# A change to a kernel

A Trainium2 kernel in raw Bass. Each change is traced through the code before it is run; then its result is given, and at the end why.

## The inputs

From the reference program:

~~~python
kernel_name = 'mk_gnn_ffn_d2_gnn_r32_c33bc7'
~~~

The reference program's inputs, by name, type and shape:

~~~text
x: float32 [3125, 256]
src: int32 [50000]
dst: int32 [50000]
edge_attr_2: float32 [50000, 2]
edge_type_16: int32 [50000]
edge_weight: float32 [50000]
L0_gnn_W_forward: float32 [64, 256]
L0_gnn_W_reverse: float32 [64, 256]
L0_gnn_attn_forward: float32 [1, 4, 64]
L0_ffn_router_w1: float32 [256, 128]
L0_ffn_router_b1: float32 [128]
L0_ffn_router_w2: float32 [128, 6]
L0_ffn_router_b2: float32 [6]
L0_ffn_expert_w1: float32 [6, 256, 256]
L0_ffn_expert_b1: float32 [6, 256]
L0_ffn_expert_w2: float32 [6, 256, 256]
L0_ffn_expert_b2: float32 [6, 256]
L0_ffn_expert_w3: float32 [6, 256, 256]
L0_ffn_expert_b3: float32 [6, 256]
L1_gnn_basis1: float32 [8, 256, 256]
L1_gnn_att1: float32 [16, 8]
L1_gnn_root1: float32 [256, 256]
L1_gnn_bias1: float32 [256]
L1_gnn_ln1_g: float32 [256]
L1_gnn_ln1_b: float32 [256]
L1_gnn_basis2: float32 [8, 256, 256]
L1_gnn_att2: float32 [16, 8]
L1_gnn_root2: float32 [256, 256]
L1_gnn_bias2: float32 [256]
L1_gnn_ln2_g: float32 [256]
L1_gnn_ln2_b: float32 [256]
L1_ffn_router_w: float32 [32, 256]
L1_ffn_router_b: float32 [32]
L1_ffn_W1: float32 [32, 256, 64]
L1_ffn_b1: float32 [32, 64]
L1_ffn_W2: float32 [32, 64, 256]
L1_ffn_b2: float32 [32, 256]
~~~

## The kernel

This version passes the check below. Parts that the changes do not touch are left out, as marked.

~~~python
from contextlib import ExitStack
import concourse.bass as bass
from concourse import mybir
ALU = mybir.AluOpType
ACT = mybir.ActivationFunctionType
AX = mybir.AxisListType
F32 = mybir.dt.float32
BF16 = mybir.dt.bfloat16
I32 = mybir.dt.int32
U32 = mybir.dt.uint32
I16 = mybir.dt.int16
P = 128
N = 3125
NT = 25
G = 5
NG = NT // G
GN = G * P
HB = GN // 2
D = 256
E = 50000
ET = (E + P - 1) // P
U = 4
GT = (ET + U - 1) // U
ETP = GT * U
NOWHERE = 4096
HEADS = 4
F = 64
C0 = F + HEADS
T0W = 2 * C0
MW = F + 1 + HEADS
S0W = HEADS * (F + 1) + 1
R = 16
B = 8
X0 = 6
# ... lines 35 to 39 left out
class Steps:
    def __init__(self, eng, sem):
        self.eng, self.sem = eng, sem
        self.before, self.n, self.turn, self.per_turn = 0, 0, None, 0
    def enter(self, turn, per_turn):
        self.before += self.n
        self.turn, self.per_turn, self.n = turn, per_turn, 0
    def leave(self, turns):
        assert self.n == self.per_turn, f"steps a turn: {self.n}"
        self.before += turns * self.per_turn
        self.turn, self.n = None, 0
    def step(self, ins):
        ins.then_inc(self.sem, 1)
        self.n += 1
        if self.turn is None:
            self.eng.wait_ge(self.sem, self.before + self.n)
        else:
            self.eng.wait_ge(self.sem, self.turn * self.per_turn + (self.before + self.n))
            self.eng.nop(nofuse=True)
def hold(eng, sem, value):
    eng.wait_ge(sem, value)
    eng.nop(nofuse=True)
def build(nc, a, out, STOP=99):
    ctx = ExitStack()
    with ctx:
        def sb(name, shape, dt=F32):
            return ctx.enter_context(nc.sbuf_tensor(name, shape, dt))
        def sem(name):
            return ctx.enter_context(nc.semaphore(name))
# ... lines 69 to 71 left out
        x_res = sb("x_res", [P, NT, D])
        region_a = sb("region_a", [P, 9216])
        region_b = sb("region_b", [P, 4096])
        region_m = sb("region_m", [P, GT * U * MW])
# ... lines 76 to 82 left out
        onehot = sb("onehot", [P, U, P])
# ... lines 84 to 104 left out
        att_cur = sb("att_cur", [P, B])
# ... lines 106 to 117 left out
        h_res = region_a[:, 0:NT * D].rearrange("p (t d) -> p t d", d=D)
        rows_bc = region_a[:, 6656:6656 + 6 * D].rearrange("p (l c d) -> p l c d", l=2, c=3)
        root = region_a[:, 8192:8192 + 4 * D].rearrange("p (l k d) -> p l k d", l=2, k=2)
        negmask = region_a[0:X1, 0:1024].bitcast(BF16)
        ohT = region_a[0:X1, 1024:1024 + GN]
        ohTb = region_a[0:X1, 1664:1664 + GN // 2].bitcast(BF16)
        xb2 = region_a[0:X1, 2048:2048 + D]
        rwT = region_a[:, 2304:2304 + 2 * X1].rearrange("p (k n) -> p k n", k=2)
        rb = region_a[:, 2368:2368 + X1]
        xb1 = region_a[:, 2400:2400 + M1]
        outs = region_a[:, 2432:2432 + G * D].rearrange("p (t d) -> p t d", d=D)
        dir_e = region_b[:, 0:2 * ETP].rearrange("p (t c) -> p t c", c=2)
        rev = region_b[:, 800:800 + U * C0].rearrange("p (j c) -> p j c", c=C0)
        rhs0 = region_b[:, 1072:1072 + U * (S0W + 1)].rearrange("p (j c) -> p j c", c=S0W + 1)
        t0s = region_b[:, 1072:1072 + G * T0W].rearrange("p (j c) -> p j c", c=T0W)
        dstT = region_b[:, 2120:2120 + 512].bitcast(I32).rearrange("p (j c) -> p j c", c=P)
# ... lines 134 to 140 stand in the diff
        at = 16384
# ... lines 142 to 148 stand in the diff
        at += 2 * GN
        xn5 = region_m[:, at:at + G * D].rearrange("p (t d) -> p t d", d=D)
        at += G * D
        xT5 = region_m[:, at:at + 2 * GN].rearrange("p (k n) -> p k n", k=2)
        at += 2 * GN
        rw1 = region_m[:, at:at + 2 * P].rearrange("p (k n) -> p k n", k=2)
        assert at + 2 * P <= GT * U * MW
        xw1 = region_m[:, 0:4096].rearrange("p (k n) -> p k n", k=2)
        xw2 = region_m[:, 4096:8192].rearrange("p (m n) -> p m n", m=M1)
        hmT = region_m[:, 8192:8192 + M1 * GN].rearrange("p (m n) -> p m n", m=M1)
        bank = [ctx.enter_context(nc.psum_tensor(f"bank{i}", [P, 512], F32)) for i in range(8)]
        meta_loaded, x_loaded, gatw_loaded, ident_loaded = map(sem, (
            "meta_loaded", "x_loaded", "gatw_loaded", "ident_loaded"))
        ffn0_loaded, small0_loaded, basis_loaded, rows_loaded, ffn1_loaded = map(sem, (
            "ffn0_loaded", "small0_loaded", "basis_loaded", "rows_loaded", "ffn1_loaded"))
        consts_done, bounds_ready, bounds_max, ranges_done, relidx_done = map(sem, (
            "consts_done", "bounds_ready", "bounds_max", "ranges_done", "relidx_done"))
        attw_done, wcat_done = map(sem, ("attw_done", "wcat_done"))
        var_ready, std_ready, xn_ready, turned, xT_ready = map(sem, (
            "var_ready", "std_ready", "xn_ready", "turned", "xT_ready"))
        t_product, t_staged, t_stored = map(sem, ("t_product", "t_staged", "t_stored"))
# ... lines 170 to 176 stand in the diff
        wrel_done = sem("wrel_done")
        rw1_loaded = sem("rw1_loaded")
        r_rootx, r_based, r_even, r_odd, r_evenout, r_oddout = [
            [sem(f"{n}{l}") for l in range(2)] for n in (
                "r_rootx", "r_based", "r_even", "r_odd", "r_evenout", "r_oddout")]
        r_stored = [[sem(f"r_stored{l}_{c}") for c in range(4)] for l in range(2)]
        e_ready, e_summed, e_read, e_var, e_std, e_posted = [
            [sem(f"{n}{l}") for l in range(2)] for n in (
                "e_ready", "e_summed", "e_read", "e_var", "e_std", "e_posted")]
        got = [[sem(f"got{l}_{j}") for j in range(U)] for l in range(3)]
        used = [[sem(f"used{l}_{j}") for j in range(U)] for l in range(3)]
        x_logits, x_oh, x_ohturned, x_ohT, x_h, x_hT, x_o, x_oread, x_stored = map(sem, (
            "x_logits", "x_oh", "x_ohturned", "x_ohT", "x_h", "x_hT", "x_o", "x_oread", "x_stored"))
        dve_step, pool_step = map(sem, ("dve_step", "pool_step"))
        x_d = a["x"].rearrange("(t p) d -> p t d", p=P)
        gat_rows = gat_table.rearrange("(t p) c -> p t c", p=P)
        rel_rows = [rel_table[l].rearrange("(t p r) d -> p t (r d)", p=P, r=R) for l in range(2)]
        out_rows = out.rearrange("(t p) d -> p t d", p=P)
        small_loads = 6 + 2 * X0
        def walk(eng, t):
            return (eng.value_load(ranges[0:1, 0, bass.ds(t, 1)], min_val=0, max_val=ET),
                    eng.value_load(ranges[0:1, 1, bass.ds(t, 1)], min_val=U, max_val=GT * U),
                    eng.value_load(ranges[0:1, 2, bass.ds(t, 1)], min_val=0, max_val=NT * GT * U))
# ... lines 200 to 203 left out
        def _(sp):
            def load(dst, src, done):
                sp.dma_start(dst, src).then_inc(done, 16)
            sp.nop().then_inc(t_stored, 16)
            for l in range(2):
# ... lines 209 to 221 stand in the diff
            load(onehot[0:F, 2:4, :], a["wr"].rearrange("f (k n) -> f k n", k=2), gatw_loaded)
            load(ring[0:F, 0, 0:HEADS], a["attn_T"], gatw_loaded)
            load(ident[:, :], a["ident"], ident_loaded)
            for e in range(X0):
                for w, name in enumerate(("ew1", "ew2", "ew3")):
                    load(ew[e][w], a[name][e].rearrange("(k p) n -> p k n", p=P), ffn0_loaded)
            load(rb1[:, :], a["rb1"].rearrange("(p o) -> p o", o=1), small0_loaded)
            load(rw2[:, :], a["rw2"], small0_loaded)
            load(rb2[:, :], a["rb2"].partition_broadcast(P), small0_loaded)
            for e in range(X0):
                load(eb1[:, e, :], a["eb1T"][:, e, :], small0_loaded)
                load(eb2[:, e, :], a["eb2T"][:, e, :], small0_loaded)
            load(eb3[:, :], a["eb3"], small0_loaded)
# ... lines 235 to 249 stand in the diff
                    load(root[:, l, :, :], a[f"root{l}"].rearrange("(k p) n -> p k n", p=P), rows_loaded)
            def store_rel(l):
                with sp.Fori(0, NT) as t:
                    for c in range(4):
                        sp.wait_ge(r_evenout[l], t * 4 + (c + 3))
                        sp.wait_ge(r_oddout[l], t * 4 + (c + 3))
                        sp.dma_start(rel_rows[l][:, bass.ds(t, 1), c * 1024:(c + 1) * 1024],
                                     stage[:, c * 1024:(c + 1) * 1024].unsqueeze(1)).then_inc(r_stored[l][c], 16)
# ... lines 258 to 261 left out
            if STOP >= 8:
                sp.wait_ge(r_based[1], NT + 1)
                load(xw1, a["xw1"].rearrange("(k p) n -> p k n", p=P), ffn1_loaded)
                load(xw2, a["xw2"].rearrange("(m p) n -> p m n", p=P), ffn1_loaded)
# ... lines 266 to 270 left out
                with sp.Fori(0, NG) as g:
                    sp.wait_ge(x_oread, g * 3 + 4)
                    sp.dma_start(out_rows[:, bass.ds(g * G, G), :], outs).then_inc(x_stored, 16)
                sp.wait_ge(x_stored, 16 * (NG + 1))
            else:
                last = {1: (s0_read, NT + 1), 3: (f_oread, NG * 21 + 1), 4: (r_based[0], NT + 1),
                        5: (e_posted[0], NT), 6: (r_based[1], NT + 1), 7: (e_posted[1], NT)}[STOP]
                sp.wait_ge(last[0], last[1])
                sp.wait_ge(small0_loaded, small_loads * 16)
                sp.wait_ge(ffn0_loaded, X0 * 3 * 16)
                srct = {4: base, 5: h_res, 6: base}
                sp.dma_start(out_rows, srct[STOP] if STOP in srct else x_res[:, :, :]).then_inc(x_stored, 16)
                sp.wait_ge(x_stored, 32)
        @block.gpsimd
        def _(pool):
# ... lines 286 to 293 left out
            pool.partition_all_reduce(xT5[:, 0, 0:2 * NT], xT5[:, 1, 0:2 * NT], P,
                                      bass.bass_isa.ReduceOp.max).then_inc(bounds_max, 1)
            def gather(l, j, table, width):
                pool.indirect_dma_start(
                    out=ring[:, j, 0:width], out_offset=None, in_=table,
                    in_offset=bass.IndirectOffsetOnAxis(ap=idx4[:, j:j + 1], axis=0)).then_inc(got[l][j], 16)
            pool.wait_ge(meta_loaded, 6 * 16)
            pool.wait_ge(t_stored, 16 * (NG + 1))
            with pool.Fori(0, GT) as i:
# ... lines 303 to 306 left out
            pool.partition_all_reduce(gmx[:, :], mx[:, :], P, bass.bass_isa.ReduceOp.max).then_inc(gmax_ready, 1)
            if STOP >= 3:
                pool.wait_ge(small0_loaded, small_loads * 16)
                steps = Steps(pool, pool_step)
                for l in range(2):
                    pool.wait_ge(basis_loaded, 16 * (l + 1))
# ... lines 313 to 326 stand in the diff
            for l in range(2):
                if STOP >= 5 + 2 * l:
# ... lines 329 to 331 left out
                    with pool.Fori(0, NT) as t:
                        lo, cnt, q0 = walk(pool, t)
                        with pool.Fori(0, cnt, U) as r:
                            for j in range(U):
                                hold(pool, e_ready[l], q0 + r + (j + 1))
                                gather(l, j, rel_table[l], D)
        @block.scalar
        def _(act):
# ... lines 340 to 347 stand in the diff
                hold(act, var_ready, k + 1)
                act.activation(std[:, :], veps[:, :], ACT.Sqrt).then_inc(std_ready, 1)
            def copy_turned(k):
                hold(act, turned, k + 2)
                act.activation(xT5[:, 0, 0:512], bank[0][:, :], ACT.Copy)
                act.activation(xT5[:, 1, 0:512], bank[2][:, :], ACT.Copy)
                act.activation(xT5[:, :, 512:GN], bank[1][:, 0:256].rearrange("p (k n) -> p k n", k=2),
                               ACT.Copy).then_inc(xT_ready, 1)
            with act.Fori(0, NG) as g:
                std_group(g)
                copy_turned(g)
            act.wait_ge(meta_loaded, 6 * 16)
            with act.Fori(0, GT) as i:
                d4 = dir_e[:, bass.ds(i * U, U), :]
                for j in range(U):
                    hold(act, got[2][j], (i + 1) * 16)
                    act.activation(rev[:, j, :], ring[:, j, C0:T0W], ACT.Copy,
                                   scale=d4[:, j, 1:2]).then_inc(g0_rev, 1)
            act.wait_ge(exp_in, 1)
# ... lines 367 to 372 stand in the diff
                            for nb in range(2):
                                hold(act, f_h1, g * (X0 * 4) + (e * 4 + m * 2 + nb + 1))
                                act.activation(h1T[:, e % 2, m, nb * HB:(nb + 1) * HB], bank[nb][:, 0:HB],
                                               ACT.Relu, bias=eb1[:, e, m:m + 1]).then_inc(f_h1T, 1)
                    def h2_out(e):
                        for m in range(2):
                            for nb in range(2):
# ... lines 380 to 387 stand in the diff
                                       bias=rb1[:, 0:1]).then_inc(f_rhT, 1)
                    h1_out(0)
# ... lines 390 to 396 left out
                    act.activation(wT[:, 0:512], bank[6][0:X0, :], ACT.Copy)
                    act.activation(wT[:, 512:GN], bank[7][0:X0, 0:P], ACT.Copy).then_inc(f_wT, 1)
# ... lines 399 to 416 stand in the diff
                    act.activation(std[:, 0:1], veps[:, 0:1], ACT.Sqrt).then_inc(e_std[l], 1)
            for l in range(2):
                if STOP >= 4 + 2 * l:
                    rel_groups(l)
                if STOP >= 5 + 2 * l:
                    seg_std(l)
# ... lines 423 to 430 stand in the diff
                    act.activation(ohT[:, 0:512], bank[3][0:X1, :], ACT.Copy)
                    act.activation(ohT[:, 512:GN], bank[1][0:X1, 256:384], ACT.Copy).then_inc(x_ohT, 1)
                    for m in range(M1):
                        for nb in range(2):
                            u = m * 2 + nb
                            hold(act, x_h, g * (2 * M1) + (u + 1))
                            act.activation(hmT[:, m, nb * HB:(nb + 1) * HB], bank[4 + u % 3][:, 0:HB], ACT.Relu,
# ... lines 438 to 451 stand in the diff
            pe.wait_ge(gatw_loaded, 5 * 16)
            for d in range(2):
                for k in range(2):
                    last = pe.matmul(bank[5][:, (d * 2 + k) * HEADS:(d * 2 + k + 1) * HEADS],
                                     onehot[0:F, 2 * d + k, :], ring[0:F, 0, 0:HEADS], start=True, stop=True)
            last.then_inc(attw_done, 1)
            pe.wait_ge(ident_loaded, 16)
# ... lines 459 to 464 stand in the diff
                            last = pe.matmul(bank[3 + half][:, i * T0W:(i + 1) * T0W],
# ... lines 466 to 470 left out
            with pe.Fori(0, NT) as t:
                lo, cnt, q0 = walk(pe, t)
# ... lines 473 to 487 stand in the diff
                            for nb in range(2):
# ... lines 489 to 495 left out
                    def h2_product(e):
                        hold(pe, f_h1T, g * (X0 * 4) + (e * 4 + 4))
                        for m in range(2):
                            for nb in range(2):
                                u = e * 4 + m * 2 + nb
                                if u >= 2:
                                    hold(pe, f_h2T, g * (X0 * 4) + (u - 1))
# ... lines 503 to 507 left out
                    def o_unit(e, pair, product):
                        u = (e + 1) * 3 + pair
                        hold(pe, f_oread, g * 21 + (max(u - 1, 0) + 1))
                        for i, j in enumerate(range(2 * pair, min(2 * pair + 2, G))):
                            last = product(bank[4 + u % 2][:, i * D:(i + 1) * D], j)
                        last.then_inc(f_o, 1)
                    def o_product(e):
                        hold(pe, f_h2T, g * (X0 * 4) + (e * 4 + 4))
                        def product(o, j):
                            for k in range(2):
                                last = pe.matmul(o, h2T[:, e % 2, k, j * P:(j + 1) * P], ew[e][2][:, k, :],
                                                 start=(k == 0), stop=(k == 1))
# ... lines 520 to 526 stand in the diff
                                             start=(k == 0), stop=(k == 1))
                        last.then_inc(f_rh, 1)
# ... lines 529 to 546 left out
                    for e in range(2, X0):
                        h1_product(e)
# ... lines 549 to 559 stand in the diff
                        for k in range(2):
                            last = pe.matmul(bank[3][:, 0:D], xT5[:, k, j * P:(j + 1) * P], root[:, l, k, :],
                                             start=(k == 0), stop=(k == 1))
                        last.then_inc(r_rootx[l], 1)
                        for c in range(4):
                            for half, (out_of, done) in enumerate(((r_evenout[l], r_even[l]),
                                                                   (r_oddout[l], r_odd[l]))):
                                hold(pe, out_of, g * (4 * G) + (j * 4 + c + 1))
                                for k in range(2):
                                    col = c * 1024 + half * 512
                                    last = pe.matmul(bank[4 + 2 * (c % 2) + half][:, :],
# ... lines 571 to 576 stand in the diff
                    hold(pe, e_read[l], t + 1)
                    zero_product(bank[0], D, True)
                    with pe.Fori(0, cnt, U) as r:
                        for j in range(U):
                            hold(pe, e_ready[l], q0 + r + (j + 1))
                            hold(pe, got[l][j], ((q0 + r) // U) * 16 + 16)
                            pe.matmul(bank[0][:, 0:D], onehot[:, j, :], ring[:, j, :], start=False, stop=False,
                                      skip_group_check=True).then_inc(used[l][j], 1)
# ... lines 585 to 592 stand in the diff
                    edge_sums(l)
# ... lines 594 to 600 stand in the diff
                            last = pe.matmul(bank[7][:, j * X1:(j + 1) * X1], xT5[:, k, j * P:(j + 1) * P],
                                             rwT[:, k, :], start=(k == 0), stop=(k == 1))
# ... lines 603 to 622 left out
                    for pair in range(3):
                        if pair == 2:
                            hold(pe, x_oread, g * 3 + 2)
                        for i, j in enumerate(range(2 * pair, min(2 * pair + 2, G))):
                            o = bank[3 + 4 * (pair % 2)][:, i * D:(i + 1) * D]
# ... lines 628 to 631 left out
                        last.then_inc(x_o, 1)
        @block.vector
# ... lines 634 to 644 stand in the diff
                steps.step(last)
                for j in range(G):
                    last = v.bn_aggr(mv[:, j, :], stats[:, j, :])
                steps.step(last)
# ... lines 649 to 654 stand in the diff
                last.then_inc(xn_ready, 1)
            v.wait_ge(meta_loaded, 6 * 16)
# ... lines 657 to 664 left out
            first = iota_n[:, :].rearrange("p (n q) -> p n q", q=P)[:, :, 0:1].broadcast_to([P, NT, 4])
            def row(x):
                return x.unsqueeze(1).broadcast_to([P, NT, 4])
# ... lines 668 to 693 left out
            while d < NT:
                steps.step(v.tensor_copy(sums[1 - cur][:, 0:d], sums[cur][:, 0:d]))
                steps.step(v.tensor_tensor(sums[1 - cur][:, d:NT], sums[cur][:, d:NT], sums[cur][:, 0:NT - d],
                                           ALU.add))
# ... lines 698 to 701 left out
            v.scalar_tensor_tensor(rel_idx[:, :], src_idx[:, 0:ETP], float(R), et_i, ALU.mult, ALU.add)
# ... lines 703 to 705 left out
            for d in range(2):
                for k in range(2):
                    last = v.tensor_copy(wcat[:, k, d * C0 + F:(d + 1) * C0],
# ... lines 709 to 717 stand in the diff
                    .then_inc(t_staged, 1)
# ... lines 719 to 725 stand in the diff
            v.wait_ge(wcat_done, 1)
            for j in range(U):
                v.tensor_copy(idx4[:, j:j + 1], src_idx[:, j:j + 1]).then_inc(used[2][j], 1)
            with v.Fori(0, GT) as i:
                next4 = src_idx[:, bass.ds(i * U + U, U)]
                m4 = msg[:, bass.ds(i * U, U), :]
                d4 = dir_e[:, bass.ds(i * U, U), :]
                for j in range(U):
                    hold(v, g0_rev, i * U + (j + 1))
                    v.scalar_tensor_tensor(m4[:, j, 0:F], ring[:, j, 0:F], d4[:, j, 0:1], rev[:, j, 0:F],
                                           ALU.mult, ALU.add)
                    v.scalar_tensor_tensor(m4[:, j, F + 1:MW], ring[:, j, F:C0], d4[:, j, 0:1], rev[:, j, F:C0],
                                           ALU.mult, ALU.add)
# ... lines 739 to 741 left out
            scores = msg[:, :, F + 1:MW]
            v.tensor_reduce(mx[:, :], scores.rearrange("p t h -> p h t"), AX.X, ALU.max).then_inc(lmax_ready, 1)
            v.wait_ge(lmax_ready, 1)
            steps.step(v.scalar_tensor_tensor(scores, scores, 0.2, scores, ALU.mult, ALU.max))
            v.wait_ge(gmax_ready, 1)
            steps.step(v.scalar_tensor_tensor(glr[:, :], gmx[:, :], 0.2, gmx[:, :], ALU.mult, ALU.max))
            v.tensor_tensor(scores, scores, glr[:, :].unsqueeze(1).broadcast_to([P, GT * U, HEADS]),
                            ALU.subtract).then_inc(exp_in, 1)
            v.wait_ge(exp_out, 1)
            heads = bank[5][:, 0:S0W - 1].rearrange("p (h c) -> p h c", h=HEADS)
            with v.Fori(0, NT) as t:
                steps.enter(t, 2)
                lo, cnt, q0 = walk(v, t)
                nodes = iota_n[:, bass.ds(t * P, P)]
# ... lines 756 to 768 stand in the diff
                steps.step(v.reciprocal(rden[:, :], den[:, :]))
                v.tensor_copy(rcnt[:, bass.ds(t, 1)], rden[:, HEADS:HEADS + 1])
                xt = x_res[:, bass.ds(t, 1), :].rearrange("p o d -> p (o d)")
                for h in range(HEADS):
                    last = v.scalar_tensor_tensor(xt[:, h * F:(h + 1) * F], heads[:, h, 0:F], rden[:, h:h + 1],
                                                  xt[:, h * F:(h + 1) * F], ALU.mult, ALU.add)
                last.then_inc(s0_read, 1)
            steps.leave(NT)
# ... lines 777 to 782 stand in the diff
                        for pair in range(3):
                            u = (e + 1) * 3 + pair
                            hold(v, f_o, g * 21 + (u + 1))
                            if e >= 0:
                                hold(v, f_oread, g * 21 + (u - 1))
                            js = range(2 * pair, min(2 * pair + 2, G))
                            if e < 0:
                                xs = x_res[:, bass.ds(g * G + js[0], len(js)), :].rearrange("p t d -> p (t d)")
                                last = v.tensor_tensor(xs, bank[4 + u % 2][:, 0:len(js) * D], xs, ALU.add)
                            else:
                                xs = x_res[:, bass.ds(g * G + js[0], len(js)), :]
                                for i, j in enumerate(js):
                                    last = v.scalar_tensor_tensor(
                                        xs[:, i, :], bank[4 + u % 2][:, i * D:(i + 1) * D],
                                        wsel[:, 0, j, e:e + 1], xs[:, i, :], ALU.mult, ALU.add)
# ... lines 798 to 804 stand in the diff
                        rb2[:, :].unsqueeze(1).broadcast_to([P, G, X0]), ALU.add))
                    steps.step(v.tensor_reduce(gate[:, :, 2:3].rearrange("p t o -> p (t o)"), lg[:, :, 0:X0],
# ... lines 807 to 810 left out
                    steps.step(v.tensor_reduce(gate[:, :, 3:4].rearrange("p t o -> p (t o)"), lg[:, :, 0:X0],
                                               AX.X, ALU.add))
                    steps.step(v.reciprocal(gate[:, :, 2:3], gate[:, :, 3:4]))
                    steps.step(v.tensor_tensor(pr[:, :, 0:X0], lg[:, :, 0:X0], each(gate[:, :, 2:3], X0), ALU.mult))
# ... lines 815 to 823 left out
                    steps.step(v.tensor_scalar(gate[:, :, 2:3], gate[:, :, 1:2], 1.0, None, ALU.add))
                    steps.step(v.reciprocal(gate[:, :, 2:3], gate[:, :, 2:3]))
                    steps.step(v.tensor_tensor(gate[:, :, 3:4], gate[:, :, 1:2], gate[:, :, 2:3], ALU.mult))
                    for c in range(2):
                        steps.step(v.tensor_tensor(
                            wsel[:, c], iota_x[:, 0:X0].unsqueeze(1).broadcast_to([P, G, X0]),
                            each(idxf[:, :, c:c + 1], X0), ALU.is_equal))
                        steps.step(v.tensor_tensor(wsel[:, c], wsel[:, c], each(gate[:, :, 2 + c:3 + c], X0), ALU.mult))
# ... lines 832 to 837 stand in the diff
            lgb = onehot[:, 0:2, :].rearrange("p a b -> p (a b)")
            def rel_groups(l):
# ... lines 840 to 851 stand in the diff
                        steps.step(v.tensor_tensor(lgb, lgb, rows_bc[:, l, 0, :], ALU.add))
                        for c in range(4):
# ... lines 854 to 856 left out
                            if c == 3:
                                v.scalar_tensor_tensor(
# ... lines 859 to 864 stand in the diff
                y, z = xn5[:, 0, :], xn5[:, 1, :]
                with v.Fori(0, NT) as t:
                    steps.enter(t, 6)
                    lo, cnt, q0 = walk(v, t)
                    nodes = iota_n[:, bass.ds(t * P, P)]
                    with v.Fori(0, cnt, U) as r:
                        d4 = dst_f[:, bass.ds(tile_of(lo, r), U)]
                        e4 = ea[:, bass.ds(tile_of(lo, r), U)]
                        i4 = rel_idx[:, bass.ds(tile_of(lo, r), U)]
                        for j in range(U):
                            hold(v, used[l][j], (q0 + r) // U + 1)
                            v.tensor_scalar(onehot[:, j, :], nodes, d4[:, j:j + 1], e4[:, j:j + 1],
                                            ALU.is_equal, ALU.mult)
                            v.tensor_copy(idx4[:, j:j + 1], i4[:, j:j + 1]).then_inc(e_ready[l], 1)
                    hold(v, e_summed[l], t + 1)
                    v.scalar_tensor_tensor(y, bank[0][:, 0:D], rcnt[:, bass.ds(t, 1)],
                                           base[:, bass.ds(t, 1), :].rearrange("p o d -> p (o d)"),
                                           ALU.mult, ALU.add).then_inc(e_read[l], 1)
# ... lines 883 to 885 left out
                    v.tensor_scalar(veps[:, 0:1], mv[:, 0, 1:2], EPS, None, ALU.add).then_inc(e_var[l], 1)
                    hold(v, e_std[l], t + 1)
                    steps.step(v.reciprocal(rstd[:, 0:1], std[:, 0:1]))
                    steps.step(v.tensor_scalar(z, y, mv[:, 0, 0:1], rstd[:, 0:1], ALU.subtract, ALU.mult))
                    steps.step(v.tensor_tensor(z, z, rows_bc[:, l, 1, :], ALU.mult))
                    steps.step(v.tensor_tensor(z, z, rows_bc[:, l, 2, :], ALU.add))
                    if l == 0:
                        v.tensor_scalar(h_res[:, bass.ds(t, 1), :].rearrange("p o d -> p (o d)"), z, 0.0, None,
                                        ALU.max).then_inc(e_posted[l], 1)
                    else:
                        xt = x_res[:, bass.ds(t, 1), :].rearrange("p o d -> p (o d)")
                        v.scalar_tensor_tensor(xt, z, 0.0, xt, ALU.max, ALU.add).then_inc(e_posted[l], 1)
                steps.leave(NT)
                v.wait_ge(e_posted[l], NT)
            for l in range(2):
                if STOP >= 4 + 2 * l:
                    if l == 0:
# ... lines 903 to 914 stand in the diff
                    for j in range(G):
# ... lines 916 to 921 left out
                    v.tensor_tensor(oh[:, :, :], iota_x[:, :].unsqueeze(1).broadcast_to([P, G, X1]),
                                    idxf[:, :, 0:1].broadcast_to([P, G, X1]), ALU.is_equal).then_inc(x_oh, 1)
                    hold(v, x_stored, (g + 1) * 16)
                    for pair in range(3):
                        hold(v, x_o, g * 3 + (pair + 1))
                        n = min(2, G - 2 * pair)
                        v.scalar_tensor_tensor(
# ... lines 929 to 931 left out
                            ALU.max, ALU.add).then_inc(x_oread, 1)
# ... lines 933 to 986 left out
~~~

## The check

Each version is built for the chip and then run in the instruction-level simulator with its race detector on. The run must end, and the outputs must be finite and agree with the reference within bounds. A version can fail by a data race, a semaphore race, a deadlock, NaN or inf, wrong values, a read of memory that it has not written, or a refusal by the build. The simulator fills memory that was never written with NaN and refuses most reads of bytes that still belong to an earlier tile. The race detector takes semaphore waits and drains, with what follows from them, as order. Queue order serves between TensorE's matmuls and transposes, except in the row-tile case below; on another engine it does not order a compute instruction's write after an earlier compute instruction's read, whatever the distance. It also counts as data races, when nothing orders them, two engines on one PSUM bank and 32-partition quadrant, reads included; two matmuls from different row tiles of one tiling mode into one bank and quadrant; and two Pool instructions in which different Q7 cores both read or both write the same 16 partitions, the cores being counted from each operand's start partition. A wait on an engine's compute instruction covers its earlier compute instructions. Most reads of SBUF or PSUM bytes last written under another tensor's name are refused, padding included.

## Change 1, to the kernel above

~~~diff
--- before.py
+++ after.py
@@ -134,7 +134,7 @@
         et_i = region_b[:, 2632:2632 + ETP].bitcast(I32)
         dst_i = region_b[:, 3028:3028 + ETP].bitcast(I32)
         wcat = region_b[:, 3424:3424 + 2 * T0W].rearrange("p (k c) -> p k c", k=2)
-        basis = region_b[:, :].rearrange("p (b k n) -> p b k n", b=B, k=2)
+        basis = [x.rearrange("p (b k n) -> p b k n", b=B, k=2) for x in (region_b[:, :], region_a[:, 0:4096])]
         stage = region_b
         msg = region_m[:, :].rearrange("p (t c) -> p t c", c=MW)
         wrel = [region_m[:, l * 8192:(l + 1) * 8192].rearrange("p (k n) -> p k n", k=2) for l in range(2)]
@@ -142,7 +142,8 @@
         base = region_m[:, at:at + NT * D].rearrange("p (t d) -> p t d", d=D)
         h1T = region_m[:, at:at + 2560].rearrange("p (s m n) -> p s m n", s=2, m=2)
         h2T = region_m[:, at + 2560:at + 5120].rearrange("p (s m n) -> p s m n", s=2, m=2)
-        wacc = region_m[:, at + 5120:at + 6144].rearrange("p (s k n) -> p s k n", s=2, k=2)
+        wacc = [x.rearrange("p (s k n) -> p s k n", s=2, k=2)
+                for x in (region_m[:, at + 5120:at + 6144], region_a[:, 4096:5120])]
         at += NT * D
         rhT = region_m[:, at:at + GN]
         wT = region_m[0:X0, at + GN:at + 2 * GN]
@@ -170,7 +171,7 @@
         g0_rev, lmax_ready, gmax_ready, exp_in, exp_out = map(sem, (
             "g0_rev", "lmax_ready", "gmax_ready", "exp_in", "exp_out"))
         s0_ready, s0_summed, s0_read = map(sem, ("s0_ready", "s0_summed", "s0_read"))
-        s0_used = [sem(f"s0_used{j}") for j in range(U)]
+        s0_used = [sem(f"s0_used{h}") for h in range(2)]
         f_rh, f_rhT, f_logits, f_softin, f_softout, f_gap, f_gapexp, f_w, f_wturned, f_wT = map(sem, (
             "f_rh", "f_rhT", "f_logits", "f_softin", "f_softout", "f_gap", "f_gapexp", "f_w", "f_wturned", "f_wT"))
         f_h1, f_h1T, f_h2, f_h2T, f_o, f_oread = map(sem, ("f_h1", "f_h1T", "f_h2", "f_h2T", "f_o", "f_oread"))
@@ -209,13 +210,13 @@
                 for c in range(4):
                     sp.nop().then_inc(r_stored[l][c], 16)
             sp.nop().then_inc(x_stored, 16)
-            load(x_res[:, :, :], x_d, x_loaded)
             load(dstT, a["dst_rows"], meta_loaded)
             load(dst_i, a["dst_t"], meta_loaded)
             load(src_idx[:, 0:ETP], a["src_t"], meta_loaded)
             load(et_i, a["et_t"], meta_loaded)
             load(ea[:, :], a["ea_t"], meta_loaded)
             load(dir_e, a["dir_t"], meta_loaded)
+            load(x_res[:, :, :], x_d, x_loaded)
             load(wcat[:, :, 0:F], a["wf_T"].rearrange("(k p) f -> p k f", p=P), gatw_loaded)
             load(wcat[:, :, C0:C0 + F], a["wr_T"].rearrange("(k p) f -> p k f", p=P), gatw_loaded)
             load(onehot[0:F, 0:2, :], a["wf"].rearrange("f (k n) -> f k n", k=2), gatw_loaded)
@@ -235,15 +236,14 @@
             for l in range(2):
                 load(att_bc[:, l, :], a[f"att{l}"].partition_broadcast(P), small0_loaded)
             with sp.Fori(0, NG) as g:
-                sp.wait_ge(t_staged, (g + 1) * 2)
+                sp.wait_ge(t_staged, g * 2 + 3)
                 sp.dma_start(gat_rows[:, bass.ds(g * G, G), :], t0s).then_inc(t_stored, 16)
             if STOP >= 2:
                 sp.wait_ge(s0_read, NT + 1)
-                load(basis, a["basis0"].rearrange("b (k p) n -> p b k n", p=P), basis_loaded)
+                load(basis[0], a["basis0"].rearrange("b (k p) n -> p b k n", p=P), basis_loaded)
                 load(rw1, a["rw1"].rearrange("(k p) n -> p k n", p=P), rw1_loaded)
-                sp.wait_ge(wrel_done, R)
-                load(basis, a["basis1"].rearrange("b (k p) n -> p b k n", p=P), basis_loaded)
                 sp.wait_ge(f_oread, NG * 21 + 1)
+                load(basis[1], a["basis1"].rearrange("b (k p) n -> p b k n", p=P), basis_loaded)
                 for l in range(2):
                     for c, name in enumerate(("bias", "ln_g", "ln_b")):
                         load(rows_bc[:, l, c, :], a[f"{name}{l}"].partition_broadcast(P), rows_loaded)
@@ -313,14 +313,16 @@
                     with pool.Fori(0, R) as r:
                         steps.enter(r, 2 * B - 1)
                         steps.step(pool.tensor_copy(att_cur[:, :], att_bc[:, l, bass.ds(r * B, B)]))
-                        steps.step(pool.tensor_scalar(wacc[:, 0], basis[:, 0], att_cur[:, 0:1], None, ALU.mult))
+                        def product(o, b):
+                            return pool.tensor_tensor(o, basis[l][:, b], att_cur[:, b:b + 1].unsqueeze(1)
+                                                      .broadcast_to([P, 2, D]), ALU.mult)
+                        steps.step(product(wacc[l][:, 0], 0))
                         for b in range(1, B):
-                            steps.step(pool.tensor_scalar(wacc[:, 1], basis[:, b], att_cur[:, b:b + 1], None,
-                                                          ALU.mult))
+                            steps.step(product(wacc[l][:, 1], b))
                             if b < B - 1:
-                                steps.step(pool.tensor_tensor(wacc[:, 0], wacc[:, 0], wacc[:, 1], ALU.add))
+                                steps.step(pool.tensor_tensor(wacc[l][:, 0], wacc[l][:, 0], wacc[l][:, 1], ALU.add))
                             else:
-                                pool.tensor_tensor(wrel[l][:, :, bass.ds(r * D, D)], wacc[:, 0], wacc[:, 1],
+                                pool.tensor_tensor(wrel[l][:, :, bass.ds(r * D, D)], wacc[l][:, 0], wacc[l][:, 1],
                                                    ALU.add).then_inc(wrel_done, 1)
                                 hold(pool, wrel_done, r + (l * R + 1))
                     steps.leave(R)
@@ -340,8 +342,8 @@
             for l in range(2):
                 for j in range(U):
                     act.nop().then_inc(used[l][j], 1)
-            for j in range(U):
-                act.nop().then_inc(s0_used[j], 1)
+            for h in range(2):
+                act.nop().then_inc(s0_used[h], 1)
             for l in range(2):
                 act.nop().then_inc(r_evenout[l], 2)
             def std_group(k):
@@ -367,6 +369,8 @@
             act.activation(msg[:, :, F + 1:MW], msg[:, :, F + 1:MW], ACT.Exp).then_inc(exp_out, 1)
             if STOP >= 2:
                 act.wait_ge(small0_loaded, small_loads * 16)
+                std_group(NG)
+                copy_turned(NG)
                 with act.Fori(0, NG) as g:
                     def h1_out(e):
                         for m in range(2):
@@ -380,8 +384,6 @@
                                 hold(act, f_h2, g * (X0 * 4) + (e * 4 + m * 2 + nb + 1))
                                 act.activation(h2T[:, e % 2, m, nb * HB:(nb + 1) * HB], bank[2 + nb][:, 0:HB],
                                                ACT.Relu, bias=eb2[:, e, m:m + 1]).then_inc(f_h2T, 1)
-                    std_group(g + NG)
-                    copy_turned(g + NG)
                     for nb in range(2):
                         hold(act, f_rh, g * 2 + (nb + 1))
                         act.activation(rhT[:, nb * HB:(nb + 1) * HB], bank[6 + nb][:, 0:HB], ACT.Relu,
@@ -399,18 +401,22 @@
                     for e in range(2, X0):
                         h1_out(e)
                         h2_out(e - 1)
+                    std_group(g + (NG + 1))
                     h2_out(X0 - 1)
+                    copy_turned(g + (NG + 1))
             def rel_groups(l):
                 with act.Fori(0, NG) as g:
-                    if l == 0:
-                        std_group(g + 2 * NG)
-                    copy_turned(g + (2 + l) * NG)
+                    if l == 1:
+                        copy_turned(g + (3 * NG + 1))
                     for j in range(G):
                         for c in range(4):
                             hold(act, r_even[l], g * (4 * G) + (j * 4 + c + 1))
                             hold(act, r_stored[l][c], g * (16 * G) + (j + 1) * 16)
                             act.activation(stage[:, c * 1024:c * 1024 + 512], bank[4 + 2 * (c % 2)][:, :],
                                            ACT.Copy).then_inc(r_evenout[l], 1)
+                    if l == 0:
+                        std_group(g + (2 * NG + 1))
+                        copy_turned(g + (2 * NG + 1))
             def seg_std(l):
                 with act.Fori(0, NT) as t:
                     hold(act, e_var[l], t + 1)
@@ -423,8 +429,8 @@
             if STOP >= 8:
                 act.wait_ge(ffn1_loaded, 7 * 16)
                 with act.Fori(0, NG) as g:
-                    std_group(g + 3 * NG)
-                    copy_turned(g + 4 * NG)
+                    std_group(g + (3 * NG + 1))
+                    copy_turned(g + (4 * NG + 1))
                     hold(act, x_ohturned, g + 1)
                     act.activation(ohTb[:, 0:512], bank[3][0:X1, :], ACT.Copy)
                     act.activation(ohTb[:, 512:GN], bank[1][0:X1, 256:384], ACT.Copy).then_inc(x_ohT, 1)
@@ -438,14 +444,15 @@
                                            bias=xb1[:, m:m + 1]).then_inc(x_hT, 1)
         @block.tensor
         def _(pe):
-            def turn_group(k):
+            def turn_group(k, wait=True):
                 hold(pe, xn_ready, k + 1)
                 for j in range(G):
                     for h in range(2):
                         o = bank[2 * h][:, j * P:(j + 1) * P] if j < 4 else bank[1][:, h * P:(h + 1) * P]
                         last = pe.transpose(o, xn5[:, j, h * P:(h + 1) * P], ident[:, :])
                 last.then_inc(turned, 1)
-                hold(pe, xT_ready, k + 1)
+                if wait:
+                    hold(pe, xT_ready, k + 1)
             def zero_product(dst, width, start):
                 return pe.matmul(dst[:, 0:width], zeros[:, 0:P], zeros[:, 0:width], start=start, stop=not start,
                                  skip_group_check=True)
@@ -459,6 +466,7 @@
             pe.wait_ge(wcat_done, 1)
             with pe.Fori(0, NG) as g:
                 turn_group(g)
+                hold(pe, t_staged, g * 2 + 1)
                 for half, tiles in ((0, (0, 1, 2)), (1, (3, 4))):
                     for i, j in enumerate(tiles):
                         for k in range(2):
@@ -473,15 +481,18 @@
                 hold(pe, s0_read, t + 1)
                 zero_product(bank[5], S0W, True)
                 with pe.Fori(0, cnt, U) as r:
-                    for j in range(U):
-                        hold(pe, s0_ready, q0 + r + (j + 1))
-                        pe.matmul(bank[5][:, 0:S0W], onehot[:, j, :], rhs0[:, j, 0:S0W], start=False, stop=False,
-                                  skip_group_check=True).then_inc(s0_used[j], 1)
+                    for h in range(2):
+                        hold(pe, s0_ready, q0 + r + (2 * h + 2))
+                        for j in (2 * h, 2 * h + 1):
+                            last = pe.matmul(bank[5][:, 0:S0W], onehot[:, j, :], rhs0[:, j, 0:S0W],
+                                             start=False, stop=False, skip_group_check=True)
+                        last.then_inc(s0_used[h], 1)
                 zero_product(bank[5], S0W, False).then_inc(s0_summed, 1)
             if STOP >= 2:
                 pe.wait_ge(ffn0_loaded, X0 * 3 * 16)
                 pe.wait_ge(small0_loaded, small_loads * 16)
                 pe.wait_ge(rw1_loaded, 16)
+                turn_group(NG)
                 with pe.Fori(0, NG) as g:
                     def h1_product(e):
                         for m in range(2):
@@ -520,7 +531,7 @@
                             return last
                         for pair in range(3):
                             o_unit(e, pair, product)
-                    turn_group(g + NG)
+                    hold(pe, xT_ready, g + (NG + 1))
                     for nb in range(2):
                         for k in range(2):
                             last = pe.matmul(bank[6 + nb][:, 0:HB], rw1[:, k, :], xT5[:, k, nb * HB:(nb + 1) * HB],
@@ -549,11 +560,16 @@
                         h2_product(e - 1)
                         o_product(e - 2)
                     h2_product(X0 - 1)
+                    hold(pe, f_h2T, g * (X0 * 4) + (X0 * 4 - 1))
+                    turn_group(g + (NG + 1), wait=False)
                     o_product(X0 - 2)
                     o_product(X0 - 1)
             def rel_groups(l):
                 with pe.Fori(0, NG) as g:
-                    turn_group(g + (2 + l) * NG)
+                    if l == 0:
+                        hold(pe, xT_ready, g + (2 * NG + 1))
+                    else:
+                        turn_group(g + (3 * NG + 1))
                     for j in range(G):
                         n1 = g * G + (j + 1)
                         hold(pe, r_based[l], n1)
@@ -571,6 +587,8 @@
                                                      xT5[:, k, j * P:(j + 1) * P], wrel[l][:, k, col:col + 512],
                                                      start=(k == 0), stop=(k == 1))
                                 last.then_inc(done, 1)
+                    if l == 0:
+                        turn_group(g + (2 * NG + 1), wait=False)
             def edge_sums(l):
                 with pe.Fori(0, NT) as t:
                     lo, cnt, q0 = walk(pe, t)
@@ -585,8 +603,8 @@
                     zero_product(bank[0], D, False).then_inc(e_summed[l], 1)
             for l in range(2):
                 if STOP >= 4 + 2 * l:
+                    pe.wait_ge(wrel_done, (l + 1) * R)
                     if l == 0:
-                        pe.wait_ge(wrel_done, 2 * R)
                         pe.wait_ge(rows_loaded, 8 * 16)
                     rel_groups(l)
                 if STOP >= 5 + 2 * l:
@@ -594,7 +612,7 @@
             if STOP >= 8:
                 pe.wait_ge(ffn1_loaded, 7 * 16)
                 with pe.Fori(0, NG) as g:
-                    turn_group(g + 4 * NG)
+                    turn_group(g + (4 * NG + 1))
                     hold(pe, x_oread, g * 3 + 1)
                     for j in range(G):
                         for k in range(2):
@@ -634,11 +652,11 @@
         def _(dve):
             steps = Steps(dve, dve_step)
             v = dve
-            for one in (turned, s0_read, f_oread, r_based[0], r_based[1], e_read[0], e_read[1], x_oread):
+            for one in (t_staged, turned, s0_read, f_oread, r_based[0], r_based[1], e_read[0], e_read[1], x_oread):
                 v.nop().then_inc(one, 1)
             for l in range(2):
                 v.nop().then_inc(r_oddout[l], 2)
-            def norm_group(g, k, ks):
+            def norm_group(g, k, ks, read=None, count=None):
                 hold(v, turned, k + 1)
                 for j in range(G):
                     last = v.bn_stats(stats[:, j, :], x_res[:, bass.ds(g * G + j, 1), :].rearrange("p o d -> p (o d)"))
@@ -649,6 +667,8 @@
                 v.tensor_scalar(veps[:, :], mv[:, :, 1], EPS, None, ALU.add).then_inc(var_ready, 1)
                 hold(v, std_ready, ks + 1)
                 steps.step(v.reciprocal(rstd[:, :], std[:, :]))
+                if read is not None:
+                    hold(v, read, count)
                 for j in range(G):
                     last = v.tensor_scalar(xn5[:, j, :], x_res[:, bass.ds(g * G + j, 1), :].rearrange(
                         "p o d -> p (o d)"), mv[:, j, 0:1], rstd[:, j:j + 1], ALU.subtract, ALU.mult)
@@ -709,9 +729,7 @@
                                          bank[5][:, (d * 2 + k) * HEADS:(d * 2 + k + 1) * HEADS])
             last.then_inc(wcat_done, 1)
             v.wait_ge(x_loaded, 16)
-            with v.Fori(0, NG) as g:
-                steps.enter(g, 3)
-                norm_group(g, g, g)
+            def stage_table(g):
                 hold(v, t_stored, (g + 1) * 16)
                 hold(v, t_product, g * 2 + 1)
                 v.tensor_copy(t0s[:, 0:3, :], bank[3][:, 0:3 * T0W].rearrange("p (j c) -> p j c", c=T0W))\
@@ -719,7 +737,13 @@
                 hold(v, t_product, g * 2 + 2)
                 v.tensor_copy(t0s[:, 3:5, :], bank[4][:, 0:2 * T0W].rearrange("p (j c) -> p j c", c=T0W))\
                     .then_inc(t_staged, 1)
-            steps.leave(NG)
+            norm_group(0, 0, 0)
+            with v.Fori(0, NG - 1) as g:
+                steps.enter(g, 3)
+                norm_group(g + 1, g + 1, g + 1)
+                stage_table(g)
+            steps.leave(NG - 1)
+            stage_table(NG - 1)
             v.memset(msg[:, :, F:F + 1], 1.0)
             v.wait_ge(t_stored, (NG + 1) * 16)
             v.memset(rhs0[:, :, S0W - 1:S0W], 1.0)
@@ -756,13 +780,16 @@
                 with v.Fori(0, cnt, U) as r:
                     m4 = msg[:, bass.ds(tile_of(lo, r), U), :]
                     d4 = dst_f[:, bass.ds(tile_of(lo, r), U)]
-                    for j in range(U):
-                        hold(v, s0_used[j], (q0 + r) // U + 1)
-                        v.tensor_scalar(onehot[:, j, :], nodes, d4[:, j:j + 1], None, ALU.is_equal)
-                        v.tensor_tensor(rhs0[:, j, 0:S0W - 1].rearrange("p (h c) -> p h c", h=HEADS),
-                                        m4[:, j, 0:F + 1].unsqueeze(1).broadcast_to([P, HEADS, F + 1]),
-                                        m4[:, j, F + 1:MW].unsqueeze(2).broadcast_to([P, HEADS, F + 1]),
-                                        ALU.mult).then_inc(s0_ready, 1)
+                    turn = v.snap((q0 + r) // U + 1)
+                    for h in range(2):
+                        js = slice(2 * h, 2 * h + 2)
+                        hold(v, s0_used[h], turn)
+                        for j in (2 * h, 2 * h + 1):
+                            v.tensor_scalar(onehot[:, j, :], nodes, d4[:, j:j + 1], None, ALU.is_equal)
+                        v.tensor_tensor(rhs0[:, js, 0:S0W - 1].rearrange("p j (h c) -> p j h c", h=HEADS),
+                                        m4[:, js, 0:F + 1].unsqueeze(2).broadcast_to([P, 2, HEADS, F + 1]),
+                                        m4[:, js, F + 1:MW].unsqueeze(3).broadcast_to([P, 2, HEADS, F + 1]),
+                                        ALU.mult).then_inc(s0_ready, 2)
                 hold(v, s0_summed, t + 1)
                 v.tensor_scalar(den[:, 0:HEADS], heads[:, :, F], 1e-10, None, ALU.add)
                 steps.step(v.tensor_scalar(den[:, HEADS:HEADS + 1], bank[5][:, S0W - 1:S0W], 1.0, None, ALU.add))
@@ -777,6 +804,7 @@
             v.wait_ge(s0_read, NT + 1)
             if STOP >= 2:
                 v.wait_ge(small0_loaded, small_loads * 16)
+                norm_group(0, NG, NG)
                 with v.Fori(0, NG) as g:
                     steps.enter(g, 18)
                     def o_read(e):
@@ -798,7 +826,6 @@
                             last.then_inc(f_oread, 1)
                     def each(x, n):
                         return x.broadcast_to([P, G, n])
-                    norm_group(g, g + NG, g + NG)
                     hold(v, f_logits, g + 1)
                     steps.step(v.tensor_tensor(
                         lg[:, :, 0:X0], bank[3][:, 0:G * 8].rearrange("p (j c) -> p j c", c=8)[:, :, 0:X0],
@@ -832,6 +859,8 @@
                     v.tensor_tensor(wsel[:, 0], wsel[:, 0], wsel[:, 1], ALU.add).then_inc(f_w, 1)
                     hold(v, f_w, g + 1)
                     for e in range(-1, X0):
+                        if e == X0 - 2:
+                            norm_group((g + 1) % NG, g + (NG + 1), g + (NG + 1))
                         o_read(e)
                 steps.leave(NG)
                 v.wait_ge(f_oread, NG * 21 + 1)
@@ -840,12 +869,11 @@
                 with v.Fori(0, NG) as g:
                     steps.enter(g, (3 if l == 0 else 0) + 2 * G)
                     if l == 0:
-                        norm_group(g, g + 2 * NG, g + 2 * NG)
                         hold(v, xn_ready, g + (2 * NG + 1))
                     else:
-                        hold(v, turned, g + (3 * NG + 1))
+                        hold(v, turned, g + (3 * NG + 2))
                         v.tensor_copy(xn5[:, :, :], h_res[:, bass.ds(g * G, G), :]).then_inc(xn_ready, 1)
-                        hold(v, xn_ready, g + (3 * NG + 1))
+                        hold(v, xn_ready, g + (3 * NG + 2))
                     for j in range(G):
                         hold(v, r_rootx[l], g * G + (j + 1))
                         steps.step(v.tensor_tensor(lgb, bank[3][:, 0:D], xn5[:, j, :], ALU.add))
@@ -859,6 +887,8 @@
                                     base[:, bass.ds(g * G + j, 1), :].rearrange("p o d -> p (o d)"), b[:, D:2 * D],
                                     rcnt[:, bass.ds(g * G + j, 1)], lgb, ALU.mult, ALU.add).then_inc(r_based[l], 1)
                             v.tensor_copy(stage[:, c * 1024 + 512:(c + 1) * 1024], b[:, :]).then_inc(r_oddout[l], 1)
+                    if l == 0:
+                        norm_group((g + 1) % NG, g + (2 * NG + 1), g + (2 * NG + 1), r_based[0], g * G + (G + 1))
                 steps.leave(NG)
                 v.wait_ge(r_based[l], NT + 1)
             def edge_sums(l):
@@ -903,12 +933,14 @@
                         v.wait_ge(rows_loaded, 8 * 16)
                     rel_groups(l)
                 if STOP >= 5 + 2 * l:
+                    if l == 0:
+                        v.wait_ge(wrel_done, 2 * R)
                     edge_sums(l)
             if STOP >= 8:
                 v.wait_ge(ffn1_loaded, 7 * 16)
                 with v.Fori(0, NG) as g:
                     steps.enter(g, 7)
-                    norm_group(g, g + 4 * NG, g + 3 * NG)
+                    norm_group(g, g + (4 * NG + 1), g + (3 * NG + 1))
                     hold(v, x_logits, g + 1)
                     steps.step(v.tensor_tensor(lg[:, :, :], bank[7][:, 0:G * X1].rearrange("p (j c) -> p j c", c=X1),
                                                rb.unsqueeze(1).broadcast_to([P, G, X1]), ALU.add))
~~~

### Trace

1. Hunks in order.
- `basis` and `wacc` become lists; index 1 lies in `region_a[:, 0:4096]` and `[:, 4096:5120]`.
- `s0_used` goes from four semaphores to two.
- The `x_res` load moves after the `meta_loaded` loads.
- SP waits for `t_staged` at `g * 2 + 3`. The wait on `wrel_done` before the `basis1` load goes, and that load now follows the `f_oread` wait.
- Pool forms products with a broadcast `tensor_tensor`.
- ACT, PE and DVE pipeline the normalisation: groups k = NG, NG+1.. run one ahead, and `turn_group` gains `wait=False`.
- PE's `wrel_done` wait becomes `(l + 1) * R`; DVE waits for 2R before `edge_sums(0)`.
- The s0 loop works on pairs of tiles, with `snap` and increments of 2.

2. Table phase. `t_staged` starts at 1 by DVE's nop. PE at g holds `g * 2 + 1`: 1 for g=0, 3 for g=1 (stage 0 done), 9 for g=4. SP waits for 3, 5, .. 11. DVE's `norm_group(g + 1, ...)` holds `turned` at g+2, which is 1 plus g+1 turns, and PE gives that before its product wait. `stage_table(4)` holds `t_stored` at 80, which is 16 + 4*16. ACT writes `xT5` for g+1 only after `turned`, which follows product g in TensorE order. `norm_group(0, 0, 0)` takes three steps outside the loop; `enter` adds them to `before`, and 3 a turn matches. This closes.

3. s0 phase. The nop gives each `s0_used[h]` 1; PE adds 1 a turn, and `turn` is 1, 2, and so on. DVE adds 2 per half; PE holds +2 and +4. The `s0_used[h]` increment sits on the second matmul of the pair, so both tiles of the half are free. The operands are [128, 2, 4, 65], three free dims each, which the three 3-D patterns of `s3s3d3_tt` hold. `onehot` for both tiles precedes the incrementing instruction.

4. Space. `region_a` 0:5120 sits below `rows_bc` at 6656 and inside the 0:6400 of `h_res`. DVE writes `h_res` only after `v.wait_ge(wrel_done, 2 * R)`. `wacc[0]` at 21504:22528 overlaps `base`, but PE's wait for R ends Pool's l=0 use before `r_rootx` lets DVE write `base`. `stage` over `basis[0]` closes by the same wait. Pool's broadcast operands are SBUF, shape [128, 2, 256].

5. FFN pipeline. Before the loop `turn_group(NG)` brings `turned` to 7 and `xT_ready` to 6; PE holds 6 at g=0. In the loop, norm k=g+6 holds `turned` at g+7: 7 at g=0. `turn_group(g + 6, wait=False)` overwrites banks 0, 1, 2. `h2_product(5)` held `f_h1T` at 24 a turn, so banks 0 and 1 are read; the hold at `X0 * 4 - 1` = 23 covers unit 22 in bank 2. Next turn PE holds `xT_ready` at g+6, incremented after `h2_out(5)`, so bank 3 is free too.

6. Can that phase deadlock? DVE reaches the norm after `o_read(3)`; PE issues `o_product(3)` before `h2_product(5)`. ACT's `std_group` comes after `h2_out(4)`, and DVE gives `var_ready` without needing anything that ACT does later. PE's `h2_product(5)` and `turn_group` then get `f_h2T` and `xn_ready`, and `o_product(4)` needs only reads that DVE makes afterwards. No cycle. At g=4, `(g + 1) % NG` is 0, whose `x_res` rows were finished in g=0.

7. Basis loads. `load(basis[0], ...)` and `load(basis[1], ...)` both add 16 to `basis_loaded`; Pool waits at `16 * (l + 1)`, so 16 first. The removed `sp.wait_ge(wrel_done, R)` kept the second load until Pool had passed its first wait and used basis 0. Now SP waits only `sp.wait_ge(f_oread, NG * 21 + 1)`. Does that imply the first wait was passed?

8. `f_oread` comes from DVE, fed by PE and ACT. PE waits for `ffn0_loaded`, `small0_loaded` and `rw1_loaded`; none waits for `basis_loaded`, and no FFN read touches `wrel`. Pool's last earlier tie is `gmax_ready`, before its basis wait. `rw1` is issued after basis 0 on SP, but the Trainium skill's DMA page says completion is not FIFO per issuing engine, so `rw1_loaded` proves nothing of basis 0. Both loads may be in flight, and Pool's wait for 16 can be met by a mix of their increments. The page warns of two DMAs in flight sharing one semaphore. This is a semaphore race: the increment of basis 1 is unordered with Pool's first wait.

9. rel_groups(0). PE holds `xT_ready` at 11 for g=0, given by k=10 in FFN's last turn. DVE's next norm holds `r_based[0]` at g*5+6, so the xn5 reads are finished. At g=4 an extra k=15 is normalised and turned; l=1 starts at k=16 with `turned` 17, consistent.

10. What follows that extra turn on PE? `turn_group(g + (2 * NG + 1), wait=False)` ends the loop, then `edge_sums(0)` holds `e_read[0]` at 1, already given by DVE's starting nop, and issues `zero_product(bank[0], D, True)`. ACT's `copy_turned(15)` reads `bank[0][:, :]` after `turned`, and PE has no hold on `xT_ready` at 16. So PE's write and ACT's read of bank 0 are unordered: a second fault, a PSUM race, certain but reached only after all five rel groups.

11. Remaining places. In l=1 and the last phase `turn_group` keeps its wait; indices 16..20 and 21..25 agree with `turned` and `std_ready` (3NG+1 on). DVE's `y`/`z` writes over xn5 follow `e_summed`, hence PE's transposes.

12. Two faults stand. The shared `basis_loaded` comes first, as the second load is issued at the end of the FFN, before rel_groups(0) completes; the bank 0 race follows at the entry to `edge_sums(0)`. The forecast is a failure by the semaphore race, with the PSUM race as the alternative should the detector not report the first.

Verdict before the run: it fails with a semaphore race (chance of passing: 5 in 100).

### Result

The version failed with a data race.

~~~text
PsumBankConflict: PSUM bank conflict (core 0): PE WRITE(bank0) and the earlier Activation READ(bank0) both use PSUM bank 0, partitions 0-31, and nothing orders them: the earlier instruction is Activation instruction #825 and engine PE is only synchronized with Activation instructions through #824.
Prior Instruction I-1197 : ACT Activation out=[dt.float32@region_m_set+25344:[[27048, 128], [1, 512]]] in=[dt.float32@bank0_set:[[512, 128], [1, 512]], 0, 1, 0] func=ActivationFunctionType.Copy 
Current Instruction I-2503 :  PE Matmult out=[dt.float32@bank0_set:[[512, 128], [1, 256]]] in=[dt.bfloat16@zeros_set:[[261, 128], [1, 256]], dt.bfloat16@zeros_set:[[261, 128], [1, 128]]] start_tensor_calc=True stop_tensor_calc=False tile_size=(128, 128) tile_position=(0, 0) 
  Fil
~~~

## Trying a fix

Step 10 found this: I-1197 is the `xT5[:, 0, 0:512]` copy, #825, and I-2503 the `zero_product(bank[0], D, True)`, ordered only through #824. PE must hold `xT_ready` at 16 before `edge_sums(0)`. Step 8's `basis_loaded` needs a wait between its loads.

~~~diff
--- before.py
+++ after.py
@@ -244,4 +244,5 @@
                 load(rw1, a["rw1"].rearrange("(k p) n -> p k n", p=P), rw1_loaded)
                 sp.wait_ge(f_oread, NG * 21 + 1)
+                sp.wait_ge(basis_loaded, 16)
                 load(basis[1], a["basis1"].rearrange("b (k p) n -> p b k n", p=P), basis_loaded)
                 for l in range(2):
@@ -590,4 +591,6 @@
                     if l == 0:
                         turn_group(g + (2 * NG + 1), wait=False)
+                if l == 0:
+                    hold(pe, xT_ready, 3 * NG + 1)
             def edge_sums(l):
                 with pe.Fori(0, NT) as t:
~~~

The last copy is k=15, so `xT_ready` reaches 16 once banks 0 to 2 are read; ACT needs only `turned`, already given, so no cycle arises. SP's wait puts the second basis increment after the first 16, and nothing that basis 0 needs comes later on SP. A fault in the second relation pass or the last phase may still be hidden, but the counts there agree. Chance of passing: 84 in 100.

The patched version passed the check.

The run confirms the patch, which was not run on a chip. The PE hold cures the fault and gives up the overlap of `edge_sums(0)`'s first matmul with the k=15 copies. "Step 8's `basis_loaded` needs a wait between its loads" is not borne out: no run reported it, and PE's wait on `rw1_loaded` already gives that order, so SP's wait is redundant.

## Why change 1 failed

The check's rule decides: two engines on one PSUM bank and quadrant race unless ordered. Before the change every `turn_group` ended with `hold(pe, xT_ready, k + 1)`. In `rel_groups(0)` the call now passes `wait=False` and the head of the next turn holds instead, so after g=4 nothing holds before `edge_sums(0)` writes bank 0.

A chip is exposed too: the Trainium skill's PSUM page says such a meeting raises `PSUM_COLLISION` (status 1004). The k=15 copy is never used.

The trace in hindsight. Step 10 found the reported pair and the missing hold, but step 12 put it second, behind step 8, and so forecast a semaphore race, which was false.

Step 8 went wrong at "`rw1_loaded` proves nothing of basis 0". The Trainium skill's DMA page does deny FIFO completion, but its example is a later DMA on one engine after an earlier one on 16. It also says that each engine's increment lands only after that engine's earlier writes. Both `load(basis[0], ...)` and `load(rw1, ...)` have 128 partitions outermost, so both use 16 engines. A full `rw1_loaded` therefore means that basis 0's increments have landed.

PE waits for it before the FFN, and `f_oread` comes after that. The increment of basis 1 is thus ordered after those that Pool's first wait counts, and is safe even if Pool has not yet passed that wait. That argument is from the page; the runs do not show by what reasoning the checker orders the two loads. The bank 0 pair had no such path, and step 10 rightly called it certain.

Step 6 is right that there is no cycle, but "`o_product(4)` needs only reads that DVE makes afterwards" is inexact. Its first two units wait for reads that `o_read(3)` makes before the norm, and only its third waits for one made after it.

To carry over. When a loop is pipelined by moving a wait to the head of the next turn, check what follows the last turn: another engine's next use of the bank must be ordered after the last turn's read, by that wait or by another path.
